# Sparse latent attention, cross retention and top-two expert feed-forward over eight batches

A Trainium2 kernel in raw Bass, and a series of changes to it. Each change is traced through the code, then its result is given.

Five engine programs walk the same schedule from `program`: in each step, stages a, b, c and d work on different batches, each shifted by its lead, and named semaphores (`Sig`) carry every order between engines. Stages a and b compute attention over a window plus selected far tokens, stage c adds a retention layer over a context, and stage d routes each token to two of eight experts. Pool scatters token rows into `xs_dram` at rows given by `slot`, which SP has filled with zeros from `zt`. From step 8 on, SP loads 128-row tiles, PE, ACT and DVE run the expert layers, SP stores `ot` into `ys_dram`, and Pool gathers the rows back with the same `slot`. Batches 0 to 6 form group 0 with up to 35 tiles, and batch 7 forms group 1 with up to 11.

## The inputs

The reference program's inputs, by name, type and shape:

~~~text
x: float32 [8, 256, 128]
ctx_1024: float32 [8, 256, 128]
L0_attn_W_dkv: float32 [128, 32]
L0_attn_W_uk: float32 [32, 512]
L0_attn_W_uv: float32 [32, 512]
L0_attn_W_dq: float32 [128, 64]
L0_attn_W_uq: float32 [64, 512]
L0_attn_W_qr: float32 [64, 256]
L0_attn_W_kr: float32 [128, 32]
L0_attn_W_out: float32 [512, 128]
L0_attn_idx_wq: float32 [128, 256]
L0_attn_idx_wk: float32 [128, 64]
L0_attn_idx_w: float32 [4]
L0_attn_raw_delta: float32 [16]
L0_ffn_gate_w: float32 [8, 128]
L0_ffn_w1: float32 [8, 128, 512]
L0_ffn_b1: float32 [8, 512]
L0_ffn_w2: float32 [8, 512, 128]
L0_ffn_b2: float32 [8, 128]
~~~

## The kernel

This version passes the check below. Parts that the changes do not touch are left out, as marked.

~~~python
from contextlib import ExitStack
import numpy as np
import concourse.bass as bass
from concourse import mybir
from concourse.mybir import EngineType
ALU = mybir.AluOpType
ACT = mybir.ActivationFunctionType
F32 = mybir.dt.float32
BF16 = mybir.dt.bfloat16
U32 = mybir.dt.uint32
F32R = mybir.dt.float32r
I32 = mybir.dt.int32
AX = mybir.AxisListType.X
NB, L, DM = 8, 256, 128
NH, CKV, DR, DH, CQ = 8, 32, 32, 64, 64
WIN, FAR = 64, 32
NIH = 4
RH, RD = 16, 8
NE, FF = 8, 512
TQ = 16
NT = L // TQ
T0 = WIN // TQ
SLOTS = TQ * FAR
SW = 96 + 4 * FAR
SCALE = (DH + DR) ** -0.5
EPS = 1e-5
TAKEN = -3.4e38
NS = 20
SCORES_AT = (5.5, 6, 7, 8, 9.5, 10.5, 11.5, 12.5)
LEAD_A, LEAD_C, LEAD_D = 2, 2, 4
def most_tiles(batches):
    return (2 * len(batches) * L + NE * 127) // 128
GROUPS = tuple((b, most_tiles(b)) for b in (tuple(range(NB - 1)), (NB - 1,)))
FIRST_TILE = [sum(n for _, n in GROUPS[:g]) for g in range(len(GROUPS))]
NX, NW, NO, NG = 4, 3, 3, 3
WB = FF + FF // 128 + DM
def constants():
# ... lines 38 to 41 left out
    def cut(t, n):
        s = np.arange(n)[None, :]
        return np.where(s <= t - WIN, 3e38, np.where(s > t, -1e30 * (1 + s / 256.0), -3e38))
    c["cut_a"] = cut(64 + p[:, None], 128)
    c["cut_b"] = cut(192 + p[:64, None], 192)
    half = DR // 2
    theta = 1.0 / 10000.0 ** (2.0 * np.arange(half) / DR)
    t = p[:, None] + 128 * np.arange(2)[None, :]
    pos = np.stack([t, t + np.maximum(0, t - (WIN - 1)), t], 1)
    ang = pos[..., None] * theta
    fac = np.array([SCALE, SCALE, 1.0])[None, :, None, None]
    two = lambda a, b: np.stack([a, b], 3).reshape(128, -1)
    co, si = np.cos(ang) * fac, np.sin(ang) * fac
    c["cos2"], c["sin2"] = two(co, co), two(si, si)
    c["ssin2"], c["scos2"] = two(-si, si), two(-co, co)
    rank = WIN + np.arange(FAR)
    ar = theta[np.arange(32) % half][:, None] * rank[None, :]
    sg = np.where(np.arange(32) < half, -1.0, 1.0)[:, None]
    z = np.zeros((32, FAR))
    c["rank_a"] = np.concatenate([z, np.cos(ar), sg * np.sin(ar), z])
# ... lines 62 to 66 left out
    an = t[..., None] * inv
    dec = gam[None, :] ** p[:, None]
    def table(f, sc, d):
        x = np.repeat(f(an) * sc, 2, axis=-1)[:, :, None, :] * d[:, None, :, None]
        return x.reshape(128, 2, 128)
    sign = np.tile([-1.0, 1.0], 64)
    for n, sc, d in (("q", scale, dec), ("k", 1 / scale, 1 / dec)):
        c["cos_" + n] = table(np.cos, sc, d).reshape(128, 256)
        c["sin_" + n] = (table(np.sin, sc, d) * sign).reshape(128, 256)
    c["causal"] = (p[None, :] >= p[:, None]) * 1.0
    hd = p // RD
    c["carry"] = (hd[:, None] == hd[None, :]) * (gam[hd] ** 128)[:, None]
    c["variant"] = ((p[:, None] % 32) // RD == np.arange(4)[None, :]) * 1.0
    c["expert_no"] = np.tile(np.arange(8.0), (128, 1))
    c["before"] = (p[:, None] < p[None, :]) * 1.0
    c["tile_no"] = p[:, None] * 1.0
    for g, (batches, _) in enumerate(GROUPS):
        rows = len(batches) * L
        start = np.arange(NE * rows // 128) * 128.0
        c[f"region{g}"] = np.tile(np.arange(NE) * rows, (128, 1))
        c[f"row_start{g}"] = np.tile(start, (128, 1))
    return c
class Sig:
    def __init__(self, sem, per, lead=0):
        self.sem, self.per, self.lead = sem, per, lead
    def at(self, n, k):
        return (n + self.lead) * self.per + k
class Own:
    def __init__(self, eng, sig):
        self.eng, self.sig, self.n, self.k = eng, sig, 0, 0
    def batch(self, s, n):
        self.n = n
        if s < 0:
            assert self.k in (0, self.sig.per), (self.sig.sem.name, self.k, self.sig.per)
            self.k = 0
    def did(self, ins):
        ins.then_inc(self.sig.sem, 1)
        self.k += 1
        return self.k
    def wait(self, k):
        self.eng.wait_ge(self.sig.sem, self.sig.at(self.n, k))
def four(nc, engine, row, j, top):
    return nc.values_load_multi_w_load_instructions(
        row[0:1, j:j + 4], engines=(engine,), min_val=0, max_val=top)[1]
class Inst:
    def __init__(self, n, par, half):
        self.n, self.par, self.half = n, par, half
        self.first, self.last = (isinstance(n, int) and n == k for k in (0, NB - 1))
C_USES = (("out", "V"), ("keys0", "A"), ("state", "V"), ("keys1", "A"), ("query_dims", "A"), ("queries0", "A"),
          ("scores0", "V"), ("scores1", "V"), ("scores2", "V"), ("scores3", "V"), ("queries1", "A"),
          ("scores4", "V"), ("scores5", "V"), ("scores6", "V"), ("scores7", "V"), ("retained", "V"), ("tokens", "A"))
C_AT = {name: k for k, (name, _) in enumerate(C_USES)}
C_BY = "".join(by for _, by in C_USES)
def build(nc, io, out):
    ctx = ExitStack()
    with ctx:
        sb = lambda name, shape, dt=F32: ctx.enter_context(nc.sbuf_tensor(name, shape, dt))
        pb = lambda name: ctx.enter_context(nc.psum_tensor(name, [128, 512], F32))
        def sig(name, per, lead=0):
            return Sig(ctx.enter_context(nc.semaphore(name)), per, lead)
# ... lines 127 to 129 left out
        for name, a in con.items():
            full = np.zeros((128, a.shape[1]), np.float32)
            full[:a.shape[0]] = a
            parts.append(full)
            cat[name] = (at, at + a.shape[1])
            at += a.shape[1]
        con_dram = nc.inline_tensor(np.concatenate(parts, 1), name="shape_constants").ap()
        k = np.arange(TQ)
        pick = (k[:, None] == np.arange(128)[None, :] // NH).astype(np.float32)
        hide = np.zeros((TQ, 2, SW), np.float32)
        for par in range(2):
            off = 16 * par
            r = np.arange(96)[None, :]
            hide[:, par, :96] = np.where((r >= off + 1 + k[:, None]) & (r <= off + 64 + k[:, None]), 0, -1e30)
            hide[:, par, 96:] = np.where(np.arange(128)[None, :] // FAR == k[:, None] % 4, 0, -1e30)
        mask_dram = nc.inline_tensor(np.concatenate([pick, hide.reshape(TQ, -1)], 1), name="mask_constants").ap()
        rows_of = [NE * len(b) * L for b, _ in GROUPS]
        spare = [-(-most // 4) * 512 for _, most in GROUPS]
        sorted_rows = [a + b for a, b in zip(rows_of, spare)]
        xs_dram = [nc.dram_tensor(f"sorted_tokens{g}", [n, DM], F32, kind="Internal").ap() for g, n in enumerate(sorted_rows)]
        ys_dram = [nc.dram_tensor(f"expert_rows{g}", [n, DM], F32, kind="Internal").ap() for g, n in enumerate(sorted_rows)]
        unused = [d[r:r + 512, :] for both in (xs_dram, ys_dram) for d, n in zip(both, sorted_rows) for r in range(0, n, 512)]
        slots_dram = nc.dram_tensor("far_slots", [2, (L - WIN) * FAR], BF16, kind="Internal").ap()
        cst = sb("cst", [128, at])
        C = lambda name, rows=128: cst[0:rows, cat[name][0]:cat[name][1]]
        mbf = sb("mbf", [TQ, 128 + 2 * SW], BF16)
        pick_w = mbf[:, 0:128]
        hide_m = mbf[:, 128:128 + 2 * SW].rearrange("k (a c) -> k a c", a=2)
        wkv = sb("wkv", [128, 64])
        x2 = sb("x2", [128, NB, 2, DM])
        early_w = x2[:, :, :, :].rearrange("p n t d -> p (n t d)")
        wuq, wuk, wuv = early_w[0:CQ, 0:512], early_w[0:CKV, 512:1024], early_w[0:CKV, 1024:1536]
        sm = sb("sm", [128, 4, 512])
        early_s = sm[:, :, :].rearrange("p a c -> p (a c)")
        mraw = early_s[0:TQ, 0:128 + 2 * SW]
        wuqT = early_s[:, 576:832].rearrange("p (a c) -> p a c", c=CQ)
        wukvT = early_s[:, 832:1088].rearrange("p (a c) -> p a c", c=CKV)
        wout = early_s[:, 1088:1600].rearrange("p (a c) -> p a c", c=DM)
        wqr = early_s[0:CQ, 1600:1856]
        iwq, iwk = sb("iwq", [128, 256]), sb("iwk", [128, 128])
        idxw = sb("idxw", [128, NIH])
        gate, gateT = sb("gate", [NE, DM]), sb("gateT", [DM, NE])
        b1 = sb("b1", [32, 128])
        absq = early_w[0:CQ, 1536:1792]
# ... lines 174 to 183 left out
        kiT = sb("kiT", [128, 192])
        b2x = sb("b2x", [128, NE, DM])
        ra, rb = b2x[:, 0:NIH, :], sb("rb", [64, NIH, 192])
        sa, sbb = sb("sa", [128, 128]), sb("sbb", [64, 192])
# ... lines 188 to 190 left out
        qn = sb("qn", [128, 2, NH, 128])
        pa = b2x[:, NIH:NE, :].rearrange("p (t a) d -> p t (a d)", t=2)
        pr = sb("pr", [128, 2, 256])
        g1, g2 = sb("g1", [128, 256]), sb("g2", [128, 256])
# ... lines 195 to 235 left out
        flag, upto, lid, over = sb("flag", [128, most]), sb("upto", [128, most]), sb("lid", [128, 2]), sb("over", [128, 1])
        lrow = sb("lrow", [1, len(GROUPS), 2, 128], I32)
        x2T = sb("x2T", [128, L])
        acc = sb("acc", [128, 2, 2, DM])
        w1x, w2s = sb("w1x", [128, NE, FF + 4]), sb("w2s", [128, NE, 4, DM])
        zt = acc[:, :, :, :].rearrange("p n t d -> p (n t d)")
        room = qall[:, :, :].rearrange("p a c -> p (a c)")
        xs = room[:, 0:512].rearrange("p (k d) -> p k d", k=NX)
# ... lines 244 to 252 left out
        TURNED, LATENT, WEIGHED = 0, 256, 384
# ... lines 254 to 268 left out
        s_mb, s_rot, s_sin, s_dl = (sig(n, 1) for n in ("s_mb", "s_rot", "s_sin", "s_dl"))
        s_zero = sig("s_zero", 1)
        s_pass = sig("s_pass", 0)
        a_full = sig("a_full", 15, 2)
# ... lines 273 to 288 left out
        s_nrm = sig("s_nrm", 16, 1)
        m_full = sig("m_full", 17, 2)
        m_out = sig("m_out", 17, 1)
        c_full = sig("c_full", len(C_USES), 2)
        c_freeA = sig("c_freeA", C_BY.count("A"), 1)
        c_freeV = sig("c_freeV", C_BY.count("V"), 1)
        r_ks, r_qs = sig("r_ks", 2, 1), sig("r_qs", 2, 1)
        r_k, r_q = sig("r_k", 1, 1), sig("r_q", 1, 1)
        ln_st, ln_rs = sig("ln_st", 2, 1), sig("ln_rs", 2, 1)
        own_vc = sig("own_vc", 18, 1)
        own_ac = sig("own_ac", 2, 1)
        own_gc = sig("own_gc", 4, 1)
        r_v = sig("r_v", 4, 1)
        c_x1, c_x2 = sig("c_x1", 1, 1), sig("c_x2", 1, 1)
        c_av = sig("c_av", 2, 2)
        c_ret = sig("c_ret", 2, 1)
        r_full = sig("r_full", 2, 1)
        r_lg, r_ex, r_m, r_slot = (sig(n, 1, 1) for n in ("r_lg", "r_ex", "r_m", "r_slot"))
        own_vd, own_vf, own_ad = sig("own_vd", 17, 1), sig("own_vf", 12, 1), sig("own_ad", 1, 1)
        f_st, f_rs, f_ln = (sig(n, 1, 1) for n in ("f_st", "f_rs", "f_ln"))
        f_y = sig("f_y", 1)
        d_clear, d_sent, d_b2 = sig("d_clear", 0), sig("d_sent", 64), sig("d_b2", 0)
        own_vl = sig("own_vl", 6)
        l_in, l_full, l_row = sig("l_in", 2), sig("l_full", 1), sig("l_row", 1)
        d_xs = [sig(f"d_xs{k}", 16) for k in range(NX)]
        d_ys = [sig(f"d_ys{k}", 16) for k in range(NO)]
        d_g = [sig(f"d_g{k}", 64) for k in range(NG)]
        t_flip, t_xt, t_first, t_h, t_second, t_out = (
            sig(n, 1) for n in ("t_flip", "t_xt", "t_first", "t_h", "t_second", "t_out"))
        t_w = sig("t_w", 2)
        def program(stage_a, stage_b, stage_c, stage_d, tile_list, tile, combine):
            for step in range(-2, NB + 1):
                def batch(k):
                    n = step + k
                    return Inst(n, n % 2, n // 2) if 0 <= n < NB else None
                for s in range(NS):
                    def run(f, at_, k, lead):
                        for own, i in ((at_ + lead, batch(k)), (at_ + lead - NS, batch(k + 1))):
                            if i is not None and own >= 0:
                                if own == 0:
                                    f(-1, i)
                                f(own, i)
                    if step == NB and s == 0:
                        tile_list(0)
                    run(stage_a, s, 1, LEAD_A)
                    run(stage_c, s, -1, LEAD_C)
                    if step == NB and s >= 2:
                        tile(0, 2 * s - 6)
                    run(stage_b, s, 0, 0)
# ... lines 338 to 340 left out
                    run(stage_c, s + 0.5, -1, LEAD_C)
                    if step == NB and s >= 2:
                        tile(0, 2 * s - 5)
                    run(stage_d, s + 0.5, -2, LEAD_D)
# ... lines 345 to 348 left out
            for k in range(-2, GROUPS[1][1]):
                tile(1, k)
                if k >= 0 and k % 2 == 0 and k // 2 < NB - 1:
                    combine(k // 2)
            for n in range((GROUPS[1][1] + 1) // 2, NB):
# ... lines 354 to 356 left out
        def _(sp):
            for s_ in d_put + d_out:
                sp.sem_inc(s_.sem, s_.per * s_.lead)
            def load(group, count, pairs):
                for dst, src in pairs:
                    sp.dma_start(dst, src).then_inc(group.sem, 16)
                assert 16 * len(pairs) == count
            at_ = cat["ident"]
            raw = io["raw_delta"].rearrange("(o n) -> o n", o=1)
# ... lines 366 to 376 left out
            ))
            sp.dma_start(xn[:, 0, :, :], io["x"][0].rearrange("(t p) d -> p t d", p=128)).then_inc(d_x[0].sem, 16)
            load(d_late, LATE, (
                (iwq[:, :], io["idx_wq"]), (iwk[:, 0:64], io["idx_wk"]), (iwk[:, 64:128], io["idx_wk"]),
# ... lines 381 to 386 left out
            def stage_a(s, i):
                if s == 2 and not i.last:
                    q = 1 - i.par
                    sp.wait_ge(a_full.sem, a_full.at(i.n - 1, 1))
                    sp.dma_start(xn[:, q, :, :], io["x"][i.n + 1].rearrange("(t p) d -> p t d", p=128)).then_inc(d_x[q].sem, 16)
                if s == 13:
                    row = slots_dram[i.par]
                    put = row[0:128 * FAR].rearrange("(p j) -> p j", j=FAR)
                    sp.wait_ge(a_slot.sem, a_slot.at(i.n, 2))
                    sp.dma_start(put, ja[:, :]).then_inc(d_put[i.par].sem, 16)
                    put = row[128 * FAR:].rearrange("(p j) -> p j", j=FAR)
                    sp.dma_start(put, jb[:, :]).then_inc(d_put[i.par].sem, 16)
                    sp.wait_ge(d_put[i.par].sem, d_put[i.par].at(i.half, 32))
                    sp.wait_ge(o_ready.sem, o_ready.at(i.n - 1, 6))
                    sp.dma_start(sidx[:, :], row.rearrange("(o n) -> o n", o=1).broadcast_to([128, (L - WIN) * FAR])).then_inc(d_idx[i.par].sem, 16)
            def stage_b(s, i):
                if s == 0 and i.first:
                    for q in range(4):
                        e = slice(2 * q, 2 * q + 2)
                        sp.dma_start(w1x[:, e, 0:FF], io["w1"][e].rearrange("e p f -> p e f")).then_inc(d_experts.sem, 16)
                        for h in (2 * q, 2 * q + 1):
                            sp.dma_start(w2s[:, h, :, :],
                                         io["w2"][h].rearrange("(f p) n -> p f n", p=128)).then_inc(d_experts.sem, 16)
                if s == 2:
                    sp.wait_ge(c_av.sem, c_av.at(i.n - 2, 2))
                    sp.dma_start(xr[:, i.par, :, :], io["x"][i.n].rearrange("(t p) d -> p t d", p=128)).then_inc(d_cx[i.par].sem, 16)
                    sp.dma_start(cn[:, i.par, :, :], io["ctx"][i.n].rearrange("(t p) d -> p t d", p=128)).then_inc(d_cx[i.par].sem, 16)
                if s == 3 and i.n < 4:
                    if i.first:
                        sp.wait_ge(s_zero.sem, 4)
                    for to in unused[i.n * len(unused) // 4:(i.n + 1) * len(unused) // 4]:
                        sp.dma_start(to.rearrange("(p r) d -> p (r d)", p=128), zt).then_inc(d_clear.sem, 16)
            def stage_c(s, i):
                pass
            def stage_d(s, i):
                pass
            rows = {}
            def tile_list(g):
                sp.wait_ge(l_row.sem, l_row.at(g, 1))
                sp.wait_ge(d_sent.sem, d_sent.at(GROUPS[g][0][-1], 64))
                if g == 0:
                    sp.wait_ge(d_clear.sem, 16 * len(unused))
                    sp.dma_start(b2x[:, :, :], io["b2"].rearrange("(o e) n -> o e n", o=1).broadcast_to([128, NE, DM])).then_inc(d_b2.sem, 16)
                for k in range(NX):
                    load_tile(g, k)
            def load_tile(g, k):
                t = FIRST_TILE[g] + k
                if k % 4 == 0:
                    for m, v in enumerate(four(nc, EngineType.SP, lrow[:, g, 0, :], k, sorted_rows[g] // 128 - 1)):
                        rows[g, k + m] = v
                if t >= NX:
                    sp.wait_ge(t_flip.sem, t_flip.at(t - NX, 1))
                sp.dma_start(xs[:, t % NX, :], xs_dram[g][bass.ds(rows[g, k] * 128, 128), :]).then_inc(d_xs[t % NX].sem, 16)
            def tile(g, k):
                if not 0 <= k < GROUPS[g][1]:
                    return
                t = FIRST_TILE[g] + k
                if k + NX < GROUPS[g][1]:
                    load_tile(g, k + NX)
                sp.wait_ge(t_out.sem, t_out.at(t, 1))
                sp.dma_start(ys_dram[g][bass.ds(rows[g, k] * 128, 128), :], ot[:, t % NO, :]).then_inc(d_ys[t % NO].sem, 16)
            def put_out(n):
                sp.wait_ge(f_ln.sem, f_ln.at(n, 1))
                sp.dma_start(out[n].rearrange("(t p) d -> p t d", p=128), acc[:, n % 2, :, :]).then_inc(d_out[n % 2].sem, 16)
            def combine(n):
                if n > 0:
                    put_out(n - 1)
                if n == NB - 1:
                    put_out(n)
            program(stage_a, stage_b, stage_c, stage_d, tile_list, tile, combine)
            for s_ in d_out:
                sp.wait_ge(s_.sem, s_.at(NB // 2 - 1, 16))
        @block.gpsimd
        def _(pool):
            for s_ in (own_ga, g_kv, g_q, own_gc, r_k, r_q, r_v):
                pool.sem_inc(s_.sem, s_.per * s_.lead)
            nc.gpsimd.memset(kdn[:, :, 32:96], 0.0).then_inc(s_zero.sem, 1)
            nc.gpsimd.memset(cnm[:, :, :, :], 0.0).then_inc(s_zero.sem, 1)
            nc.gpsimd.memset(high[:, :], 0xFFFFF000).then_inc(s_zero.sem, 1)
            nc.gpsimd.memset(zt, 0.0).then_inc(s_zero.sem, 1)
            pool.wait_ge(s_zero.sem, 4)
            pool.wait_ge(s_rot.sem, 2)
            TT = nc.gpsimd.tensor_tensor
            oa = Own(pool, own_ga)
            oc = Own(pool, own_gc)
            hv = lambda ap: ap.rearrange("p (h a d) -> p h a d", a=2, d=16)
            def stage_a(s, i):
                oa.batch(s, i.n)
                if s == 6:
                    pool.wait_ge(a_soft.sem, a_soft.at(i.n, 3))
                    pool.wait_ge(a_full.sem, a_full.at(i.n - 1, 11))
                    pool.wait_ge(g_spl.sem, g_spl.at(i.n - 1, 6))
                    a = oa.did(TT(ktab[:, :, 32:64], kr[:, :, :], ka[:, :, :], ALU.add))
                    b = oa.did(TT(ktab[:, :, 64:80], kr[:, :, 16:32], ka[:, :, 16:32], ALU.add))
# ... lines 481 to 487 left out
                if s in (5, 7):
                    t = (s - 5) // 2
                    pool.wait_ge(a_soft.sem, a_soft.at(i.n, t + 1))
                    pool.wait_ge(a_full.sem, a_full.at(i.n, 0))
                    a = oa.did(TT(pr[:, t, :], pr[:, t, :], pa[:, t, :], ALU.add))
                    oa.wait(a)
                    n4 = hv(pr[:, t, :])
                    pool.wait_ge(g_q.sem, g_q.at(i.n, t))
                    for kind in range(2):
                        if kind == 1:
# ... lines 498 to 505 left out
                        if kind == 0:
                            oa.did(TT(qn[:, t, :, 32:64], u, v, ALU.add))
                            oa.did(TT(qn[:, t, :, 64:96], u, v, ALU.add))
                        else:
                            TT(qn[:, t, :, 96:128], u, v, ALU.add).then_inc(g_q.sem, 1)
            def stage_b(s, i):
                pass
            def rotate(dst, src, cos, sin, t1, t2, done):
                cs, sn = (C(n).rearrange("p (t c) -> p t c", t=2) for n in (cos, sin))
                pairs = lambda ap: ap.rearrange("p t (c e) -> p t c e", e=2)
                oc.did(TT(t1[:, :, :], src, cs, ALU.mult))
                oc_last = None
# ... lines 518 to 520 left out
                TT(dst, t1[:, :, :], t2[:, :, :], ALU.add).then_inc(done.sem, 1)
            def stage_c(s, i):
                oc.batch(s, i.n)
                if s == 0:
                    pool.wait_ge(d_cx[i.par].sem, d_cx[i.par].at(i.half, 32))
                    pool.wait_ge(c_full.sem, c_full.at(i.n - 1, 3))
                    pool.wait_ge(r_q.sem, r_q.at(i.n - 1, 1))
                    rotate(rkn[:, :, :], cn[:, i.par, :, :], "cos_k", "sin_k", r1, r2, r_k)
                    pool.wait_ge(c_av.sem, c_av.at(i.n - 1, 2))
                    pool.sem_inc(s_pass.sem, 1)
                    heads = lambda ap: ap.rearrange("p t (g v e) -> p t g v e", v=4, e=RD)
                    for v in range(4):
                        nc.gpsimd.tensor_copy(heads(cnm[:, :, v, :])[:, :, :, v, :],
                                              heads(cn[:, i.par, :, :])[:, :, :, v, :]).then_inc(r_v.sem, 1)
                if s == 3:
                    pool.wait_ge(c_x1.sem, c_x1.at(i.n, 1))
                    pool.wait_ge(r_k.sem, r_k.at(i.n, 1))
                    rotate(rqn[:, :, :], x1[:, :, :], "cos_q", "sin_q", r1, r2, r_q)
            def stage_d(s, i):
                if s == 3:
                    if i.first:
                        pool.wait_ge(d_clear.sem, 16 * sum(sorted_rows) // 512)
                    pool.wait_ge(r_slot.sem, r_slot.at(i.n, 1))
                    pool.wait_ge(c_x2.sem, c_x2.at(i.n, 1))
                    g = next(g for g, (b, _) in enumerate(GROUPS) if i.n in b)
                    for k in range(2):
                        for t in range(2):
                            nc.gpsimd.indirect_dma_start(
                                xs_dram[g][:, :], bass.IndirectOffsetOnAxis(ap=slot[:, i.n, 2 * k + t:2 * k + t + 1], axis=0),
                                x2[:, i.n, t, :], None).then_inc(d_sent.sem, 16)
            experts = {}
            def fill(g, k):
                t = FIRST_TILE[g] + k
                if k % 4 == 0:
                    for m, v in enumerate(four(nc, EngineType.Pool, lrow[:, g, 1, :], k, NE - 1)):
                        experts[g, k + m] = v
                if t >= NW:
                    pool.wait_ge(t_out.sem, t_out.at(t - NW, 1))
                e = bass.ds(experts[g, k], 1)
                nc.gpsimd.tensor_copy(wt[:, t % NW, 0:FF + 4], w1x[:, e, :].rearrange("p o c -> p (o c)")).then_inc(t_w.sem, 1)
                nc.gpsimd.tensor_copy(wt[:, t % NW, FF + 4:], b2x[:, e, :].rearrange("p o c -> p (o c)")).then_inc(t_w.sem, 1)
            def gathers(n):
                g = next(g for g, (b, _) in enumerate(GROUPS) if n in b)
                if n >= NG:
                    pool.wait_ge(f_y.sem, f_y.at(n - NG, 1))
                if n == GROUPS[g][0][0]:
                    done = FIRST_TILE[g] + GROUPS[g][1]
                    for k in range(NO):
                        pool.wait_ge(d_ys[k].sem, 16 * ((done - k + NO - 1) // NO))
                for k in range(2):
                    for t in range(2):
                        nc.gpsimd.indirect_dma_start(
                            gb[:, n % NG, 2 * k + t, :], None, ys_dram[g][:, :],
                            bass.IndirectOffsetOnAxis(ap=slot[:, n, 2 * k + t:2 * k + t + 1], axis=0)).then_inc(d_g[n % NG].sem, 16)
            def tile_list(g):
                pool.wait_ge(l_row.sem, l_row.at(g, 1))
                if g == 0:
                    pool.wait_ge(d_experts.sem, EXPERTS)
                    pool.wait_ge(d_b2.sem, 16)
                    pool.wait_ge(w_free.sem, 3)
                for k in range(NW):
                    fill(g, k)
# ... lines 583 to 585 left out
            def tile(g, k):
                if k >= 0 and k + NW < GROUPS[g][1]:
                    fill(g, k + NW)
            def combine(n):
                if n + NG < NB:
                    gathers(n + NG)
# ... lines 592 to 594 left out
        def _(pe):
            for s_ in (a_full, g_full, s_full, m_full, c_full, c_av, r_full):
                pe.sem_inc(s_.sem, s_.per * s_.lead)
            MM = nc.tensor.matmul
            ident = C("ident")
            def flip(dst, src, n, lo=0):
                return MM(dst, src, ident[lo:lo + n, lo:lo + n], is_transpose=True, start=True, stop=True)
# ... lines 602 to 604 left out
            last.then_inc(w_full.sem, 1)
            for j, w in enumerate((wuk, wuv)):
                for c in range(4):
                    last = flip(bR[:, 32 * (4 * j + c):32 * (4 * j + c) + 32], w[:, 128 * c:128 * c + 128], CKV)
            last.then_inc(w_full.sem, 1)
            flip(bS[0:CQ, 0:128], wdq[:, :], 128)
            flip(bS[:, 128:136], gate[:, :], NE)
            flip(bS[:, 136:168], b1[:, :], 32).then_inc(w_full.sem, 1)
            pe.wait_ge(w_free.sem, 3)
# ... lines 614 to 630 left out
            def stage_a(s, i):
                p = i.par
                def bank(u):
# ... lines 634 to 637 left out
                    return bW[(u + p) % 2]
                full = lambda ins: ins.then_inc(a_full.sem, 1)
                if s == 0:
                    w = bank(0)
                    pe.wait_ge(d_x[p].sem, d_x[p].at(i.half, 16))
                    pe.wait_ge(w_free.sem, 7)
                    for t in range(2):
# ... lines 645 to 735 left out
            def far_latents(i, tile):
                g = tile - T0
                for c in range(4):
                    o = LATENT + 32 * c
                    flip(bM[:, o:o + 32], gs[0:32, g % 2, 128 * c:128 * c + 128], 32)
# ... lines 741 to 787 left out
            def stage_c(s, i):
                p = i.par
                def emptied(use, n=i.n):
                    u = C_AT[use]
                    f = c_freeA if C_BY[u] == "A" else c_freeV
                    pe.wait_ge(f.sem, f.at(n, C_BY[:u + 1].count(C_BY[u])))
                def bank(use):
                    u = C_AT[use]
                    emptied(C_USES[u - 1][0], i.n if u >= 1 else i.n - 1)
                    return bC
                full = lambda ins: ins.then_inc(c_full.sem, 1)
                if s == 0:
                    w = bank("out")
# ... lines 801 to 861 left out
            def stage_d(s, i):
                if s == 0:
                    pe.wait_ge(c_freeA.sem, c_freeA.at(i.n, C_BY.count("A")))
                    pe.wait_ge(r_slot.sem, r_slot.at(i.n - 1, 1))
                    for t in range(2):
                        last = MM(bR[:, 8 * t:8 * t + 8], x2T[:, 128 * t:128 * t + 128], gateT[:, :], start=True, stop=True)
                    last.then_inc(r_full.sem, 1)
                if s == 2:
                    pe.wait_ge(r_m.sem, r_m.at(i.n, 1))
                    MM(bR[:, 24:32], before[:, :], hot[:, 1, :], start=True, stop=False, skip_group_check=True)
                    MM(bR[:, 24:32], ones[:, :], hot[:, 0, :], start=False, stop=True, skip_group_check=True)
                    MM(bR[:, 16:24], before[:, :], hot[:, 0, :], start=True, stop=True, skip_group_check=True)
                    MM(bR[:, 32:40], ones[:, :], hot[:, 0, :], start=True, stop=False, skip_group_check=True)
                    MM(bR[:, 32:40], ones[:, :], hot[:, 1, :], start=False, stop=True, skip_group_check=True).then_inc(r_full.sem, 1)
# ... lines 876 to 883 left out
            def tile(g, k):
                n = GROUPS[g][1]
                if k + 2 < n:
                    t = FIRST_TILE[g] + k + 2
                    pe.wait_ge(d_xs[t % NX].sem, d_xs[t % NX].at(t // NX, 16))
                    if t >= 2:
                        pe.wait_ge(t_xt.sem, t_xt.at(t - 2, 1))
                    flip(flips[t % 2][:, 0:128], xs[:, t % NX, :], 128).then_inc(t_flip.sem, 1)
                if 0 <= k + 1 < n:
                    t = FIRST_TILE[g] + k + 1
                    pe.wait_ge(t_xt.sem, t_xt.at(t, 1))
                    pe.wait_ge(t_w.sem, t_w.at(t, 1))
                    if t >= 2:
                        pe.wait_ge(t_h.sem, t_h.at(t - 2, 1))
                    for f in range(4):
                        last = MM(firsts[t % 2][:, 128 * f:128 * f + 128], wt[:, t % NW, 128 * f:128 * f + 128], xt[:, t % 2, :],
                                  start=True, stop=True)
                    last.then_inc(t_first.sem, 1)
                if 0 <= k < n:
                    t = FIRST_TILE[g] + k
                    if k % 4 == 0:
                        for m, v in enumerate(four(nc, EngineType.PE, lrow[:, g, 1, :], k, NE - 1)):
                            experts[g, k + m] = v
                    pe.wait_ge(t_h.sem, t_h.at(t, 1))
                    if t >= 2:
                        pe.wait_ge(t_out.sem, t_out.at(t - 2, 1))
                    for f in range(4):
                        last = MM(seconds[t % 2][:, 0:128], ht[:, t % 2, f, :],
                                  w2s[:, bass.ds(experts[g, k], 1), f, :].rearrange("p o n -> p (o n)"),
                                  start=(f == 0), stop=(f == 3))
                    last.then_inc(t_second.sem, 1)
            def combine(n):
                pass
            program(stage_a, stage_b, stage_c, stage_d, tile_list, tile, combine)
        @block.scalar
        def _(act):
            for s_ in (a_free, a_soft, own_aa, s_exp, m_out, c_freeA, c_ret, ln_rs, own_ac, r_ex, own_ad, f_rs):
                act.sem_inc(s_.sem, s_.per * s_.lead)
            AC = nc.scalar.activation
# ... lines 923 to 950 left out
            def stage_a(s, i):
                p = i.par
                full = lambda u: act.wait_ge(a_full.sem, a_full.at(i.n, u + 1))
                free = lambda ins: ins.then_inc(a_free.sem, 1)
                ring = lambda u: bW[(u + p) % 2]
                oa.batch(s, i.n)
# ... lines 957 to 1047 left out
            def stage_c(s, i):
                full = lambda use: act.wait_ge(c_full.sem, c_full.at(i.n, C_AT[use] + 1))
                free = lambda ins: ins.then_inc(c_freeA.sem, 1)
                oc.batch(s, i.n)
                if s == 1:
                    rsqrt_start(i, 1)
                if s in (2, 3):
                    t = s - 2
                    full(f"keys{t}")
                    free(copy(kS[:, t, :, :], bC[:, :].rearrange("p (g c) -> p g c", g=4)))
                if s == 4:
                    full("query_dims")
                    free(copy(qT[:, :], bC[:, 0:128]))
                if s in (9, 14):
                    t = s // 14
                    act.wait_ge(c_av.sem, c_av.at(i.n, t + 1))
                    act.wait_ge(c_full.sem, c_full.at(i.n - 1, C_AT["retained"] + 1))
                    copy(rT[:, 128 * t:128 * t + 128], bR[:, 256 + 128 * t:384 + 128 * t]).then_inc(c_ret.sem, 1)
                if s in (4.5, 9):
                    full("queries0" if s == 4.5 else "queries1")
                    for v in range(4):
                        last = AC(qV[:, v, :, :], bC[:, :].rearrange("p (g c) -> p g c", g=4), ACT.Copy,
                                  scale=C("variant")[:, v:v + 1])
                    free(last)
                if s == 15:
                    rsqrt_start(i, 2)
                if s == 17:
                    full("tokens")
                    act.wait_ge(r_full.sem, r_full.at(i.n - 1, 1))
                    free(copy(x2T[:, :], bC[:, 0:256]))
            od = Own(act, own_ad)
            def stage_d(s, i):
                if s == 0:
                    act.wait_ge(r_lg.sem, r_lg.at(i.n, 1))
                    AC(ex[:, :, :], lg[:, :, :], ACT.Exp).then_inc(r_ex.sem, 1)
            def tile_list(g):
                pass
            def tile(g, k):
                if 0 <= k + 1 < GROUPS[g][1]:
                    t = FIRST_TILE[g] + k + 1
                    act.wait_ge(t_first.sem, t_first.at(t, 1))
                    if t >= 2:
                        act.wait_ge(t_second.sem, t_second.at(t - 2, 1))
                    for f in range(4):
                        last = AC(ht[:, t % 2, f, :], firsts[t % 2][:, 128 * f:128 * f + 128], ACT.Relu,
                                  bias=wt[:, t % NW, FF + f:FF + f + 1])
                    last.then_inc(t_h.sem, 1)
# ... lines 1095 to 1102 left out
        def _(dve):
# ... lines 1104 to 1106 left out
            TT, TS, STT = nc.vector.tensor_tensor, nc.vector.tensor_scalar, nc.vector.scalar_tensor_tensor
            prep = Own(dve, s_prep)
            def link(ins):
                prep.wait(prep.did(ins))
            dve.wait_ge(s_zero.sem, 4)
            nc.vector.memset(rank_t[0:32, :], 1.0)
            dve.wait_ge(s_sin.sem, 1)
# ... lines 1114 to 1145 left out
            def settled():
                dve.sem_inc(s_pass.sem, 1)
            flat = lambda ap: ap.rearrange("p t c -> p (t c)")
            twice = lambda x: x[:, :, :].rearrange("p t (g o d) -> p (t g) o d", g=4, o=1).broadcast_to([128, 8, 2, 32])
            def split(top, rest, x, done, first):
                mask = high[:, 0:1].rearrange("p (a b c) -> p a b c", a=1, b=1) if len(x.shape) == 4 else high[:, 0:1]
                TT(top.bitcast(U32), x.bitcast(U32), mask.broadcast_to(list(x.shape)), ALU.bitwise_and).then_inc(done.sem, 1)
                dve.wait_ge(done.sem, first)
                TT(rest, x, top, ALU.subtract).then_inc(done.sem, 1)
            def weighted(raw, dst, cut, n):
# ... lines 1156 to 1161 left out
            def top(i, k, sig_, s_, v, idx):
                r, what = k // 3, k % 3
                if k == 0:
                    dve.wait_ge(own_va.sem, own_va.at(i.n, 5 if sig_ is top_a else 10))
                else:
                    dve.wait_ge(sig_.sem, sig_.at(i.n, k))
# ... lines 1168 to 1176 left out
            def stage_a(s, i):
# ... lines 1178 to 1200 left out
                if s == 12:
                    dve.wait_ge(d_put[1 - i.par].sem, d_put[1 - i.par].at(i.half - 1 + i.par, 32))
                    dve.wait_ge(top_a.sem, top_a.at(i.n, 11))
                    nc.vector.tensor_copy(ja[:, :], ia[:, :]).then_inc(a_slot.sem, 1)
                    dve.wait_ge(top_b.sem, top_b.at(i.n, 11))
                    nc.vector.tensor_copy(jb[:, :], ib[:, :]).then_inc(a_slot.sem, 1)
            def stage_b(s, i):
# ... lines 1208 to 1210 left out
                if s in (1.25, 3.25, 5.25, 7.25, 9.25, 11.25):
                    s = int(s)
                    c = s // 2
                    if c == 0:
                        dve.wait_ge(d_idx[p].sem, d_idx[p].at(i.half, 16))
                    dve.wait_ge(g_full.sem, g_full.at(i.n, 2 * c - 2))
                    src = sidx[:, 2 * SLOTS * c:2 * SLOTS * (c + 1)]
# ... lines 1218 to 1263 left out
            def stage_c(s, i):
                p = i.par
                full = lambda use: dve.wait_ge(c_full.sem, c_full.at(i.n, C_AT[use] + 1))
                free = lambda ins: ins.then_inc(c_freeV.sem, 1)
                freed = lambda use: dve.wait_ge(c_freeV.sem, c_freeV.at(i.n, C_BY[:C_AT[use] + 1].count("V")))
                two = lambda ap: ap.rearrange("p (t c) -> p t c", t=2)
                oc.batch(s, i.n)
                if s == 0:
                    full("out")
                    dve.wait_ge(d_cx[p].sem, d_cx[p].at(i.half, 32))
                    free(TT(y[:, :, :], two(bC[:, 0:256]), xr[:, p, :, :], ALU.add))
                    freed("out")
# ... lines 1276 to 1308 left out
            def over_experts(r):
                return mx2[:, r, :].rearrange("p (t o) -> p t o", o=1).broadcast_to([128, 2, NE])
# ... lines 1311 to 1333 left out
            def stage_d(s, i):
                p = i.par
                od.batch(s, i.n)
                if s == 0:
                    dve.wait_ge(r_full.sem, r_full.at(i.n, 1))
                    k = od.did(nc.vector.tensor_reduce(mx2[:, 0, :], bR[:, 0:16].rearrange("p (t e) -> p t e", t=2), AX, ALU.max))
                    od.wait(k)
                    TT(lg[:, :, :], bR[:, 0:16].rearrange("p (t e) -> p t e", t=2), over_experts(0), ALU.subtract).then_inc(r_lg.sem, 1)
                if s == 1:
                    router(i)
                if s == 3:
                    dve.wait_ge(r_full.sem, r_full.at(i.n, 2))
                    g = next(g for g, (b, _) in enumerate(GROUPS) if i.n in b)
                    first = i.n == GROUPS[g][0][0]
                    since = (C(f"region{g}") if first else taken[:, :])
                    k = od.did(TT(place[:, :, :], bR[:, 16:32].rearrange("p (t e) -> p t e", t=2),
                                  since.rearrange("p (o e) -> p o e", o=1).broadcast_to([128, 2, NE]), ALU.add))
                    od.wait(k)
                    k = od.did(TT(taken[:, :], bR[:, 32:40], since, ALU.add))
                    od.wait(k)
                    k = od.did(TT(qq[:, :, :].rearrange("p (r t) e -> p r (t e)", r=2), hm[:, :, :, :].rearrange("p r t e -> p r (t e)"),
                                  place[:, :, :].rearrange("p (o t) e -> p o (t e)", o=1).broadcast_to([128, 2, 2 * NE]), ALU.mult))
                    od.wait(k)
                    k = od.did(nc.vector.tensor_reduce(qs[:, :], qq[:, :, :], AX, ALU.add))
                    od.wait(k)
                    nc.vector.tensor_copy(slot[:, i.n, :], qs[:, :]).then_inc(r_slot.sem, 1)
            ol = Own(dve, own_vl)
            def tile_list(g):
# ... lines 1362 to 1378 left out
                k = ol.did(TT(lid[:, 0:1], lid[:, 0:1], over[:, :], ALU.add))
                TS(lid[:, 1:2], lid[:, 1:2], NE - 1.0, None, ALU.min).then_inc(l_in.sem, 1)
                ol.wait(k)
                dve.sem_inc(l_in.sem, 1)
                dve.wait_ge(l_full.sem, l_full.at(g, 1))
                nc.vector.tensor_copy(lrow[:, g, :, :], bR[0:1, 0:256].rearrange("p (a t) -> p a t", a=2)).then_inc(l_row.sem, 1)
            def tile(g, k):
                n = GROUPS[g][1]
                if k + 2 < n:
                    t = FIRST_TILE[g] + k + 2
                    dve.wait_ge(t_flip.sem, t_flip.at(t, 1))
                    if t >= 2:
                        dve.wait_ge(t_first.sem, t_first.at(t - 2, 1))
                    nc.vector.tensor_copy(xt[:, t % 2, :], flips[t % 2][:, 0:128]).then_inc(t_xt.sem, 1)
                if 0 <= k < n:
                    t = FIRST_TILE[g] + k
                    dve.wait_ge(t_second.sem, t_second.at(t, 1))
                    dve.wait_ge(t_w.sem, t_w.at(t, 2))
                    if t >= NO:
                        dve.wait_ge(d_ys[t % NO].sem, d_ys[t % NO].at(t // NO - 1, 16))
                    TT(ot[:, t % NO, :], seconds[t % 2][:, 0:128], wt[:, t % NW, FF + 4:], ALU.add).then_inc(t_out.sem, 1)
# ... lines 1400 to 1417 left out
WEIGHTS, OUT_WEIGHTS, DELTA, LATE, TABLES, EXPERTS = 16 * 7, 16 * 2, 16 * 2, 16 * 5, 16 * 3, 16 * 12
_INS = ["x", "ctx_1024"] + ["L0_attn_" + n for n in (
    "W_dkv", "W_uk", "W_uv", "W_dq", "W_uq", "W_qr", "W_kr", "W_out", "idx_wq", "idx_wk", "idx_w", "raw_delta",
)] + ["L0_ffn_" + n for n in ("gate_w", "w1", "b1", "w2", "b2")]
def kernel(**inputs):
# ... lines 1423 to 1426 left out
    for name in _INS:
# ... lines 1428 to 1430 left out
        io[short] = nc.dram_tensor("in_" + name, a.shape, mybir.dt.from_np(a.dtype), kind="ExternalInput").ap()
    out = nc.dram_tensor("out", (NB, L, DM), F32, kind="ExternalOutput").ap()
# ... lines 1433 to 1436 left out
~~~

## The check

Each version is built for the chip and then run in the instruction-level simulator with its race detector on. The run must end, and the outputs must be finite and agree with the reference within bounds. A version can fail by a data race (a PSUM bank conflict among them), a semaphore race, a deadlock, NaN or inf, wrong values, a read of memory that it has not written, or a refusal by the build. The simulator fills memory that was never written with NaN and refuses most reads of bytes that still belong to an earlier tile.

## Change 1, to the kernel above

~~~diff
--- before.py
+++ after.py
@@ -425,7 +425,6 @@
                 sp.wait_ge(l_row.sem, l_row.at(g, 1))
                 sp.wait_ge(d_sent.sem, d_sent.at(GROUPS[g][0][-1], 64))
                 if g == 0:
-                    sp.wait_ge(d_clear.sem, 16 * len(unused))
                     sp.dma_start(b2x[:, :, :], io["b2"].rearrange("(o e) n -> o e n", o=1).broadcast_to([128, NE, DM])).then_inc(d_b2.sem, 16)
                 for k in range(NX):
                     load_tile(g, k)
~~~

The change removes SP's wait for all of `unused` on `d_clear` from `tile_list(0)`, leaving Pool's wait in `stage_d` as the one remaining wait on that semaphore. Two things are to be checked: whether every zero write to `ys_dram` is ordered before the stores from `ot`, and whether Pool's count on `d_clear` proves all zero writes to `xs_dram` landed before the scatters.

`unused` holds 88 blocks: 44 of `xs_dram`, then 44 of `ys_dram`. Batches 0 to 3 issue 22 each in `stage_b` at `s == 3` of steps 0 to 3, so the last `ys_dram` blocks are issued in step 3. At `s` 11 of that step, `run(stage_a, s, 1, LEAD_A)` brings batch 4 to `s == 13`, where SP issues the `ja` and `jb` stores and waits for both on `d_put[i.par]`. These span 128 and 64 partitions, so they use all 16 SDMA engines. The Trainium skill's page "DMA: Bandwidth & Descriptors" states that an engine's completion increment lands only after all earlier writes of that engine. The zeros are therefore in place when SP leaves step 3, and `ot` is stored from step 8 on.

Pool waits for `16 * sum(sorted_rows) // 512` = 16 * 44 = 704. Batches 0 and 1 issue exactly the 44 `xs_dram` blocks. Batch 2's blocks are issued in step 2, after SP's `d_put` wait in step 1, when all 704 are posted. No `ys_dram` block can stand in for an `xs_dram` block, so the scatters follow every clear.

Verdict: it passes the check.

Result: the version passed the check.

## Change 2, on top of change 1

~~~diff
--- before.py
+++ after.py
@@ -148,7 +148,8 @@
         sorted_rows = [a + b for a, b in zip(rows_of, spare)]
         xs_dram = [nc.dram_tensor(f"sorted_tokens{g}", [n, DM], F32, kind="Internal").ap() for g, n in enumerate(sorted_rows)]
         ys_dram = [nc.dram_tensor(f"expert_rows{g}", [n, DM], F32, kind="Internal").ap() for g, n in enumerate(sorted_rows)]
-        unused = [d[r:r + 512, :] for both in (xs_dram, ys_dram) for d, n in zip(both, sorted_rows) for r in range(0, n, 512)]
+        blocks = lambda both: [d[r:r + 512, :] for d, n in zip(both, sorted_rows) for r in range(0, n, 512)]
+        unused = blocks(xs_dram), blocks(ys_dram)
         slots_dram = nc.dram_tensor("far_slots", [2, (L - WIN) * FAR], BF16, kind="Internal").ap()
         cst = sb("cst", [128, at])
         C = lambda name, rows=128: cst[0:rows, cat[name][0]:cat[name][1]]
@@ -307,7 +308,8 @@
         own_vd, own_vf, own_ad = sig("own_vd", 17, 1), sig("own_vf", 12, 1), sig("own_ad", 1, 1)
         f_st, f_rs, f_ln = (sig(n, 1, 1) for n in ("f_st", "f_rs", "f_ln"))
         f_y = sig("f_y", 1)
-        d_clear, d_sent, d_b2 = sig("d_clear", 0), sig("d_sent", 64), sig("d_b2", 0)
+        d_clear = [sig(f"d_clear{k}", 0) for k in range(2)]
+        d_sent, d_b2 = sig("d_sent", 64), sig("d_b2", 0)
         own_vl = sig("own_vl", 6)
         l_in, l_full, l_row = sig("l_in", 2), sig("l_full", 1), sig("l_row", 1)
         d_xs = [sig(f"d_xs{k}", 16) for k in range(NX)]
@@ -414,8 +416,9 @@
                 if s == 3 and i.n < 4:
                     if i.first:
                         sp.wait_ge(s_zero.sem, 4)
-                    for to in unused[i.n * len(unused) // 4:(i.n + 1) * len(unused) // 4]:
-                        sp.dma_start(to.rearrange("(p r) d -> p (r d)", p=128), zt).then_inc(d_clear.sem, 16)
+                    which, half = unused[i.half], len(unused[i.half]) // 2
+                    for to in which[half:] if i.par else which[:half]:
+                        sp.dma_start(to.rearrange("(p r) d -> p (r d)", p=128), zt).then_inc(d_clear[i.half].sem, 16)
             def stage_c(s, i):
                 pass
             def stage_d(s, i):
@@ -425,6 +428,7 @@
                 sp.wait_ge(l_row.sem, l_row.at(g, 1))
                 sp.wait_ge(d_sent.sem, d_sent.at(GROUPS[g][0][-1], 64))
                 if g == 0:
+                    sp.wait_ge(d_clear[1].sem, 16 * len(unused[1]))
                     sp.dma_start(b2x[:, :, :], io["b2"].rearrange("(o e) n -> o e n", o=1).broadcast_to([128, NE, DM])).then_inc(d_b2.sem, 16)
                 for k in range(NX):
                     load_tile(g, k)
@@ -538,7 +542,7 @@
             def stage_d(s, i):
                 if s == 3:
                     if i.first:
-                        pool.wait_ge(d_clear.sem, 16 * sum(sorted_rows) // 512)
+                        pool.wait_ge(d_clear[0].sem, 16 * len(unused[0]))
                     pool.wait_ge(r_slot.sem, r_slot.at(i.n, 1))
                     pool.wait_ge(c_x2.sem, c_x2.at(i.n, 1))
                     g = next(g for g, (b, _) in enumerate(GROUPS) if i.n in b)
~~~

The change splits the zero writes and `d_clear` in two, `xs_dram` blocks on `d_clear[0]` for Pool and `ys_dram` blocks on `d_clear[1]` for SP. Two things are to be checked: whether `d_clear[0]` reaches Pool's count only after every `xs_dram` block has landed, and whether SP's wait on `d_clear[1]` orders all `ys_dram` zero writes before the `ot` stores.

`sorted_rows` is 18944 and 3584, so each element of `unused` has 37 + 7 = 44 blocks. With `i.half` as index, batches 0 and 1 take `unused[0]`: `which[:half]` is 22 blocks for the even batch and `which[half:]` the other 22 for the odd one. All of them increment `d_clear[0]`, which receives 44 * 16 = 704 in the whole kernel. Pool waits for `16 * len(unused[0])` = 704. The threshold equals the total, so every engine's increment of every `xs_dram` block must have arrived before a scatter is issued.

Batches 2 and 3 take `unused[1]` the same way and raise `d_clear[1]` by 704, in steps 2 and 3 of SP's own program. `tile_list(0)` runs at `step == NB`, `s == 0`, and waits there for `16 * len(unused[1])` = 704, again the whole total, so it is both reachable and complete. The first `ot` store is `tile(0, 0)`, at `s` 3 of that step, issued behind this wait. Each `ys_dram` zero has landed by then.

Verdict: it passes the check.

Result: the version passed the check.

## Change 3, on top of change 1

~~~diff
--- before.py
+++ after.py
@@ -85,6 +85,7 @@
         start = np.arange(NE * rows // 128) * 128.0
         c[f"region{g}"] = np.tile(np.arange(NE) * rows, (128, 1))
         c[f"row_start{g}"] = np.tile(start, (128, 1))
+        c[f"at_most{g}"] = np.tile([len(start) - 1.0, NE - 1.0], (128, 1))
     return c
 class Sig:
     def __init__(self, sem, per, lead=0):
@@ -148,7 +149,6 @@
         sorted_rows = [a + b for a, b in zip(rows_of, spare)]
         xs_dram = [nc.dram_tensor(f"sorted_tokens{g}", [n, DM], F32, kind="Internal").ap() for g, n in enumerate(sorted_rows)]
         ys_dram = [nc.dram_tensor(f"expert_rows{g}", [n, DM], F32, kind="Internal").ap() for g, n in enumerate(sorted_rows)]
-        unused = [d[r:r + 512, :] for both in (xs_dram, ys_dram) for d, n in zip(both, sorted_rows) for r in range(0, n, 512)]
         slots_dram = nc.dram_tensor("far_slots", [2, (L - WIN) * FAR], BF16, kind="Internal").ap()
         cst = sb("cst", [128, at])
         C = lambda name, rows=128: cst[0:rows, cat[name][0]:cat[name][1]]
@@ -407,15 +407,15 @@
                         for h in (2 * q, 2 * q + 1):
                             sp.dma_start(w2s[:, h, :, :],
                                          io["w2"][h].rearrange("(f p) n -> p f n", p=128)).then_inc(d_experts.sem, 16)
+                if s == 3 and i.first:
+                    sp.wait_ge(s_zero.sem, 4)
+                    for g, n in enumerate(sorted_rows):
+                        for r in range(0, n, 512):
+                            sp.dma_start(xs_dram[g][r:r + 512, :].rearrange("(p r) d -> p (r d)", p=128), zt).then_inc(d_clear.sem, 16)
                 if s == 2:
                     sp.wait_ge(c_av.sem, c_av.at(i.n - 2, 2))
                     sp.dma_start(xr[:, i.par, :, :], io["x"][i.n].rearrange("(t p) d -> p t d", p=128)).then_inc(d_cx[i.par].sem, 16)
                     sp.dma_start(cn[:, i.par, :, :], io["ctx"][i.n].rearrange("(t p) d -> p t d", p=128)).then_inc(d_cx[i.par].sem, 16)
-                if s == 3 and i.n < 4:
-                    if i.first:
-                        sp.wait_ge(s_zero.sem, 4)
-                    for to in unused[i.n * len(unused) // 4:(i.n + 1) * len(unused) // 4]:
-                        sp.dma_start(to.rearrange("(p r) d -> p (r d)", p=128), zt).then_inc(d_clear.sem, 16)
             def stage_c(s, i):
                 pass
             def stage_d(s, i):
~~~

The change drops the zero writes to `ys_dram`, issues all those to `xs_dram` in the first batch's `stage_b`, and adds `at_most` constants. Two things are to be checked: whether every `ys_dram` row that `gathers` reads has been written by a tile, and whether Pool's count on `d_clear` equals the full total of the zero writes now issued.

`gathers` reads `ys_dram` through `slot`, the same indices by which Pool scattered the tokens. A cleared row was never a usable value there: gathering zeros would drop that expert's output from the sum, so a correct kernel already needs a tile store in each gathered row. The tiles are enough in number: `most_tiles` gives 35 and 11, the bound on 128-row tiles with eight partly filled experts. Each store covers 128 full rows. Before a group's first gather Pool waits on the three `d_ys`: for group 0 the counts are 12, 12 and 11 stores, all 35; for group 1 they are 16, 15 and 15, all 46. The gathered rows are written.

The new loop in `stage_b` runs once, for `i.first`, over all `sorted_rows`: 37 + 7 = 44 writes, which add 704 to `d_clear`. Pool's `16 * sum(sorted_rows) // 512` is also 704, the entire total, so it is reachable and proves every `xs_dram` block, spare rows included. The `at_most` columns only lengthen the table, whose offsets follow `a.shape[1]`.

Verdict: it passes the check.

Result: the version passed the check.

## Change 4, on top of change 3

~~~diff
--- before.py
+++ after.py
@@ -85,7 +85,6 @@
         start = np.arange(NE * rows // 128) * 128.0
         c[f"region{g}"] = np.tile(np.arange(NE) * rows, (128, 1))
         c[f"row_start{g}"] = np.tile(start, (128, 1))
-        c[f"at_most{g}"] = np.tile([len(start) - 1.0, NE - 1.0], (128, 1))
     return c
 class Sig:
     def __init__(self, sem, per, lead=0):
@@ -538,7 +537,7 @@
             def stage_d(s, i):
                 if s == 3:
                     if i.first:
-                        pool.wait_ge(d_clear.sem, 16 * sum(sorted_rows) // 512)
+                        pool.wait_ge(d_clear.sem, 16 * sum(rows_of) // 512)
                     pool.wait_ge(r_slot.sem, r_slot.at(i.n, 1))
                     pool.wait_ge(c_x2.sem, c_x2.at(i.n, 1))
                     g = next(g for g, (b, _) in enumerate(GROUPS) if i.n in b)
~~~

The change removes the `at_most` constants and bases Pool's count on `d_clear` on `rows_of` instead of `sorted_rows`. Two things are to be checked: whether the new count proves that every `xs_dram` block a scatter writes has already been cleared, and whether the zero writes to the spare rows are ordered before `load_tile` reads `xs_dram`.

SP issues all 44 `xs_dram` zero writes at `s == 3` of step 0, a total of 704, and Pool now waits for `16 * sum(rows_of) // 512` = 512. By itself that count is met by 32 of the 44. But at `s` 11 of step 0 SP takes batch 1 through `s == 13` and waits for its two `d_put` stores, which use all 16 SDMA engines as the zero writes do. By the Trainium skill's page "DMA: Bandwidth & Descriptors", a completion increment lands behind all earlier writes of its engine, so all 44 clears have landed. Only then, in step 1, does SP load `xr` and `cn` of batch 1.

Pool waits for those loads on `d_cx[1]` in `stage_c` at `s` 18 of step 1. With the shifts `-2, LEAD_D`, `run` reaches own position 3 of batch 0 at 19 of step 1. The scatters come after, with `d_clear` already at 704.

The spare rows, 9 + 3 blocks, are among those 44. `load_tile` is issued by SP from step 8 on, after SP's own `d_put` wait, so it reads landed zeros. The dropped columns leave `cat` consistent.

Verdict: it passes the check.

Result: the version passed the check.

## Change 5, to the kernel above

This one passes the check and is taken as given; a later change starts from it.

~~~diff
--- before.py
+++ after.py
@@ -85,6 +85,7 @@
         start = np.arange(NE * rows // 128) * 128.0
         c[f"region{g}"] = np.tile(np.arange(NE) * rows, (128, 1))
         c[f"row_start{g}"] = np.tile(start, (128, 1))
+        c[f"at_most{g}"] = np.tile([len(start) - 1.0, NE - 1.0], (128, 1))
     return c
 class Sig:
     def __init__(self, sem, per, lead=0):
~~~

## Change 6, on top of change 3

~~~diff
--- before.py
+++ after.py
@@ -85,7 +85,6 @@
         start = np.arange(NE * rows // 128) * 128.0
         c[f"region{g}"] = np.tile(np.arange(NE) * rows, (128, 1))
         c[f"row_start{g}"] = np.tile(start, (128, 1))
-        c[f"at_most{g}"] = np.tile([len(start) - 1.0, NE - 1.0], (128, 1))
     return c
 class Sig:
     def __init__(self, sem, per, lead=0):
@@ -149,6 +148,7 @@
         sorted_rows = [a + b for a, b in zip(rows_of, spare)]
         xs_dram = [nc.dram_tensor(f"sorted_tokens{g}", [n, DM], F32, kind="Internal").ap() for g, n in enumerate(sorted_rows)]
         ys_dram = [nc.dram_tensor(f"expert_rows{g}", [n, DM], F32, kind="Internal").ap() for g, n in enumerate(sorted_rows)]
+        unused = [d[r:r + 512, :] for both in (xs_dram, ys_dram) for d, n in zip(both, sorted_rows) for r in range(0, n, 512)]
         slots_dram = nc.dram_tensor("far_slots", [2, (L - WIN) * FAR], BF16, kind="Internal").ap()
         cst = sb("cst", [128, at])
         C = lambda name, rows=128: cst[0:rows, cat[name][0]:cat[name][1]]
@@ -409,7 +409,7 @@
                                          io["w2"][h].rearrange("(f p) n -> p f n", p=128)).then_inc(d_experts.sem, 16)
                 if s == 3 and i.first:
                     sp.wait_ge(s_zero.sem, 4)
-                    for g, n in enumerate(sorted_rows):
+                    for g, n in enumerate(rows_of):
                         for r in range(0, n, 512):
                             sp.dma_start(xs_dram[g][r:r + 512, :].rearrange("(p r) d -> p (r d)", p=128), zt).then_inc(d_clear.sem, 16)
                 if s == 2:
@@ -425,6 +425,7 @@
                 sp.wait_ge(l_row.sem, l_row.at(g, 1))
                 sp.wait_ge(d_sent.sem, d_sent.at(GROUPS[g][0][-1], 64))
                 if g == 0:
+                    sp.wait_ge(d_clear.sem, 16 * len(unused))
                     sp.dma_start(b2x[:, :, :], io["b2"].rearrange("(o e) n -> o e n", o=1).broadcast_to([128, NE, DM])).then_inc(d_b2.sem, 16)
                 for k in range(NX):
                     load_tile(g, k)
~~~

The change removes `at_most`, limits the `xs_dram` zero writes to `rows_of`, and restores `unused` with SP's wait on `d_clear` in `tile_list(0)`. Two things are to be checked: whether the zero writes issued raise `d_clear` to the counts that Pool and SP wait for, and whether every spare row of `xs_dram` that `load_tile` reads has been written.

The loop in `stage_b` now runs over `rows_of`, 14336 and 2048 rows: 28 + 4 = 32 zero writes, each adding 16 to `d_clear`. It runs for `i.first` alone, so the semaphore ends at 512. In `stage_d` of batch 0 Pool still waits for `16 * sum(sorted_rows) // 512` = 16 * 44 = 704. SP has no further write that increments `d_clear`, so Pool stays at this wait. Pool's later instructions are then never issued: no scatter raises `d_sent`, and batch 1's `rotate(rqn[:, :, :], ...)` leaves `r_q` at 2, its lead plus batch 0, below `r_q.at(1, 1)` = 3.

SP's restored wait is a second fault: `16 * len(unused)` is 88 * 16 = 1408. A third is that rows 14336 to 18943 of group 0's `xs_dram` are left uncleared while `four` admits tile rows up to 147. Both come behind the `sp.wait_ge(d_sent.sem, ...)` of `tile_list(0)` for 448, which only Pool's scatters can raise. Pool's wait is reached first, and the run cannot end.

Verdict: it deadlocks.

Result: the version deadlocked.

~~~text
DeadlockException: Deadlock detected!
simulate(): machine quiescent with 12 timeline(s) still parked — deadlock:
  Core 0: PL is stuck at I-1321 (EventSemaphore, just before kernel.py:548): d_clear (Sem176) is 512 and must be >= 704. Everything found on this core that adds to it has run; SP I-133 (DMACopy, kernel.py:414) is the last in program order.
  Core 0: PE is stuck at I-4269 (Matmult, kernel.py:601): r_q (Sem153) is 2 and must be >= 3. PL I-1340 (TensorTensor, kernel.py:521) would add 1, but comes 13 instructions after I-1321, where PL is stuck; 6 more instructions would add to it.
  Core 0: SP is stuck at I-157 (DMACopy, kernel.py:396): a_slot (Sem132) is 8 and must be >= 10. DVE I-13076 (TensorCopy, kernel.py:1204) would add 1, but comes 125 instructions after I-12877, where DVE is stuck; 9 more instructions would add to it.
[cut]
~~~

## Change 7, on top of change 5

~~~diff
--- before.py
+++ after.py
@@ -426,7 +426,6 @@
                 sp.wait_ge(l_row.sem, l_row.at(g, 1))
                 sp.wait_ge(d_sent.sem, d_sent.at(GROUPS[g][0][-1], 64))
                 if g == 0:
-                    sp.wait_ge(d_clear.sem, 16 * len(unused))
                     sp.dma_start(b2x[:, :, :], io["b2"].rearrange("(o e) n -> o e n", o=1).broadcast_to([128, NE, DM])).then_inc(d_b2.sem, 16)
                 for k in range(NX):
                     load_tile(g, k)
~~~

The change removes SP's wait for the full `d_clear` count from `tile_list(0)`, so the `b2x` load and first `load_tile` calls no longer follow it. Two things are to be checked: whether Pool's remaining wait covers every `xs_dram` zero write before scatters and loads touch those rows, and whether each `ys_dram` zero write is ordered before the `ot` store to its rows.

Pool's wait in `stage_d` is 16 * 22528 // 512 = 704, that is 44 blocks. `unused` lists 37 + 7 `xs_dram` blocks first, and batches 0 and 1 issue slices 0 to 21 and 22 to 43 in steps 0 and 1. Before batch 2 adds to `d_clear` in step 2, SP has waited at `s` 11 of step 1 for the `ja` and `jb` stores on `d_put[i.par]`. Their increments land behind the earlier writes of all 16 engines (the Trainium skill, "DMA: Bandwidth & Descriptors"), so 704 stands for the `xs_dram` blocks alone. Scatters follow Pool's wait. `load_tile` follows `sp.wait_ge(d_sent.sem, d_sent.at(GROUPS[g][0][-1], 64))`, 448 for group 0, which those scatters raise.

The `ys_dram` blocks, 44 to 87, are issued in steps 2 and 3. At `s` 11 of step 3, `stage_a` reaches `s == 13` for batch 4, and SP waits for another `d_put` pair behind them on the same 16 engines. All the zeros have landed there. `tile` issues its first `ot` store in step 8 of the same SP program, so no zero can overwrite a stored row.

Verdict: it passes the check.

Result: the version passed the check.
